# A change to a kernel

A Trainium2 kernel in Tile for eight cores. Each change is traced through the code before it is run; then its result is given, and at the end why.

## The inputs

From the reference program:

~~~python
kernel_name = 'mk_adj_preln_d1_adj_768_a9e594'
def setup_float32(seed: int = 0):
    np.random.seed(seed)
    _w = jnp.asarray
    def _rec_inputs():
        import jax
        import jax.numpy as jnp
        _gk = jax.random.key(0)
        x = -0.0004039 + 1 * jax.random.normal(jax.random.fold_in(_gk, 1), (128, 64, 768), jnp.float32)
        _a = jax.random.bernoulli(jax.random.fold_in(_gk, 2), 0.0625, (128, 64, 64))
        _a = jnp.logical_or(_a, jnp.swapaxes(_a, -1, -2))
        _a = jnp.logical_or(_a, jnp.eye(64, dtype=bool))
        _af = _a.astype(jnp.float32)
        adj = _af
        return x, adj
    x, adj = _rec_inputs()
    def _L0_gnn_setup():
        import jax, jax.numpy as jnp
        import numpy as np
        B, S, H, L = (32, 512, 768, 2)
        def _layer_norm(z, a, b, eps=0.001):
            mu = jnp.mean(z, axis=-1, keepdims=True)
            sigma = jnp.std(z, axis=-1, keepdims=True, ddof=1)
            return (z - mu) / (sigma + eps) * a + b
        key = jax.random.key(0)
        ks = jax.random.split(key, 6)
        hidden_state = jax.random.normal(ks[0], (B, S, H), dtype=jnp.float32)
        adjacency_matrix = (jax.random.uniform(ks[1], (B, S, S)) < 0.2).astype(jnp.float32)
        W_left = 0.05 * jax.random.normal(ks[2], (L, H, H), dtype=jnp.float32)
        W_right = 0.05 * jax.random.normal(ks[3], (L, H, H), dtype=jnp.float32)
        W_lin = 0.05 * jax.random.normal(ks[4], (L, H, H), dtype=jnp.float32)
        b_lin = jnp.zeros((L, H), dtype=jnp.float32)
        ln_a = jnp.ones((L, H), dtype=jnp.float32)
        ln_b = jnp.zeros((L, H), dtype=jnp.float32)
        return {'hidden_state': hidden_state, 'adjacency_matrix': adjacency_matrix, 'W_left': W_left, 'W_right': W_right, 'W_lin': W_lin, 'b_lin': b_lin, 'ln_a': ln_a, 'ln_b': ln_b}
    _L0_gnn_all = _L0_gnn_setup()
    _L0_gnn_in = {k: v for k, v in _L0_gnn_all.items() if k in ('W_left', 'W_right', 'W_lin', 'b_lin', 'ln_a', 'ln_b', )}
    del _L0_gnn_all
    return {
        "x": x,
        "adj": adj,
        "L0_gnn_W_left": _L0_gnn_in["W_left"],
        "L0_gnn_W_right": _L0_gnn_in["W_right"],
        "L0_gnn_W_lin": _L0_gnn_in["W_lin"],
        "L0_gnn_b_lin": _L0_gnn_in["b_lin"],
        "L0_gnn_ln_a": _L0_gnn_in["ln_a"],
        "L0_gnn_ln_b": _L0_gnn_in["ln_b"],
    }
def setup_inputs():
    return {k: jnp.asarray(v).astype(jnp.bfloat16) for k, v in setup_float32(0).items()}
~~~

## The kernel

This version passes the check below.

~~~python
import math
from contextlib import ExitStack
from concourse import bass, mybir
from concourse.libnrt import (
    PhysicalAddress,
    get_dma_mask_from_physical,
    logical_to_physical_core_id,
)
from concourse.masks import make_identity
BF = mybir.dt.bfloat16
F32 = mybir.dt.float32
ACT = mybir.ActivationFunctionType
ALU = mybir.AluOpType
P = 128
D = 768
KC = 6
S = 64
NT = 8
VIA_DRAM = {0, 1, 2, 3}
SPLIT_FROM = 5
N_WARM = 9
def input_shard_spec():
    s = ("core_a", "core_b", "hbm")
    return {"x": (s, None, None), "adj": (s, None, None)}
def kernel(tc, ins, outs):
    nc = tc.nc
    x = ins["x"][:, :, :].rearrange("b s d -> (b s) d").rearrange("(t p) d -> p t d", p=P)
    adj = ins["adj"]
    wl_d, wr_d, wn_d = (ins["L0_gnn_" + k] for k in ("W_left", "W_right", "W_lin"))
    b_d, a_d, lb_d = (ins["L0_gnn_" + k] for k in ("b_lin", "ln_a", "ln_b"))
    out_v = (
        outs[0][:, :, :]
        .rearrange("b s d -> (b s) d")
        .rearrange("(r t p) d -> p r t d", r=8, p=P)
    )
    temper = 1.0 / math.sqrt(D)
    with (
        tc.sbuf_pool(name="const", bufs=1) as cp,
        tc.sbuf_pool(name="work", bufs=2) as wp,
        tc.psum_pool(name="pbig", bufs=4) as pbig,
        tc.psum_pool(name="pq", bufs=3) as pq,
        tc.psum_pool(name="pu", bufs=1) as pu,
        tc.tile_pool(name="dram", bufs=1, space=bass.MemoryType.DRAM) as dp,
    ):
        warm = cp.tile([P, 2], F32, name="warm")
        nc.vector.memset(warm[:], 0.0)
        nc.scalar.activation(warm[:], warm[:], ACT.Exp)
        ident = cp.tile([P, P], BF, name="ident")
        make_identity(nc, ident[:])
        dummy = cp.tile([P, 512], BF, name="dummy")
        nc.vector.memset(dummy[:], 0.0)
        half = cp.tile([P, 1], F32, name="half")
        nhalf = cp.tile([P, 1], F32, name="nhalf")
        nc.gpsimd.memset(half[:], 0.5)
        nc.gpsimd.memset(nhalf[:], -0.5)
        xt = cp.tile([P, NT, D], BF, name="xt")
        wq = [cp.tile([P, 2, KC, D], BF, name=f"wq{l}") for l in range(2)]
        wt = [cp.tile([P, KC, D], BF, name=f"wt{l}") for l in range(2)]
        ws = [cp.tile([P, 2, 4, 3, 384], BF, name=f"ws{l}") for l in range(2)]
        def load_w(dst, src):
            nc.sync.dma_start(out=dst, in_=src.rearrange("(c p) h -> p c h", p=P))
        def load_wt(l):
            nc.sync.dma_start_transpose(out=wt[l][:], in_=wn_d[l])
        adj_t = cp.tile([P, 4, P], BF, name="adj_t")
        adj_n = cp.tile([P, NT, S], BF, name="adj_n")
        lnrow = cp.tile([2 * KC, P], BF, name="lnrow")
        bias_bc = cp.tile([P, 2, D], BF, name="bias_bc")
        a1_bc = cp.tile([P, D], BF, name="a1_bc")
        b1_bc = cp.tile([P, D], BF, name="b1_bc")
        def bcast(ap):
            return ap.unsqueeze(0).to_broadcast([P, D])
        for t in range(2):
            nc.sync.dma_start(out=xt[:, t, :], in_=x[:, t, :])
        load_w(wq[0][:, 0, :, :384], wl_d[0][:, :384])
        load_w(wq[0][:, 0, :, 384:], wl_d[0][:, 384:])
        load_w(wq[0][:, 1], wr_d[0])
        nc.sync.dma_start(out=xt[:, 2:4, :], in_=x[:, 2:4, :])
        adj_r = adj[:, :, :].rearrange("(a m) i j -> a i m j", a=2)
        adj_nr = adj[:, :, :].rearrange("(t a) j i -> a j t i", a=2)
        load_wt(0)
        for a in range(2):
            nc.sync.dma_start(
                out=adj_t[a * S : (a + 1) * S].rearrange("i g (b j) -> i (g b) j", b=2),
                in_=adj_r[a],
            )
        for a in range(2):
            nc.sync.dma_start(out=adj_n[a * S : (a + 1) * S], in_=adj_nr[a])
        nc.sync.dma_start(out=xt[:, 4:, :], in_=x[:, 4:, :])
        def first_stats(ts):
            res = []
            for t in ts:
                mv = wp.tile([P, 2], F32, name="mv0", bufs=4)
                st = wp.tile([P, 2, 6], F32, name="st0")
                for j in range(2):
                    nc.vector.bn_stats(st[:, j, :], xt[:, t, j * 384 : (j + 1) * 384])
                nc.vector.bn_aggr(mv[:], st[:])
                rs = wp.tile([P, 1], F32, name="rs0", bufs=4)
                nc.vector.tensor_scalar_add(rs[:], mv[:, 1:2], 1e-5)
                nc.gpsimd.tensor_tensor(rs[:], rs[:], nhalf[:], op=ALU.pow)
                res.append((t, mv, rs))
            return res
        def first_shift(stats):
            res = []
            for t, mv, rs in stats:
                nm = wp.tile([P, 1], F32, name="nm0", bufs=4)
                nc.vector.scalar_tensor_tensor(
                    nm[:], mv[:, 0:1], -1.0, rs[:], op0=ALU.mult, op1=ALU.mult
                )
                res.append((t, rs, nm))
            return res
        def first_relu(t, rs, nm):
            h = wp.tile([P, D], BF, name="h0", bufs=2)
            nc.scalar.activation(h[:], xt[:, t, :], ACT.Relu, bias=nm[:], scale=rs[:])
            return h
        def head_norms():
            mv = [wp.tile([P, 2], F32, name="mv0", bufs=4) for _ in range(2)]
            st = [wp.tile([P, 2, 6], F32, name="st0") for _ in range(2)]
            rs = [wp.tile([P, 1], F32, name="rs0", bufs=4) for _ in range(2)]
            h = [wp.tile([P, D], BF, name="h0", bufs=2) for _ in range(2)]
            dg = [wp.tile([P, P], BF, name="dg", bufs=2) for _ in range(2)]
            def bn(t, j):
                nc.vector.bn_stats(st[t][:, j, :], xt[:, t, j * 384 : (j + 1) * 384])
            def center(t):
                nc.vector.bn_aggr(mv[t][:], st[t][:])
                nc.vector.tensor_scalar_add(rs[t][:], mv[t][:, 1:2], 1e-5)
                nc.gpsimd.tensor_tensor(rs[t][:], rs[t][:], nhalf[:], op=ALU.pow)
                nc.vector.tensor_scalar(
                    h[t][:], xt[:, t, :], mv[t][:, 0:1], 0.0, op0=ALU.subtract, op1=ALU.max
                )
            def diag(t):
                nc.vector.tensor_scalar_mul(dg[t][:], ident[:], rs[t][:])
            bn(0, 0)
            bn(0, 1)
            center(0)
            bn(1, 0)
            diag(0)
            bn(1, 1)
            yield h[0], dg[0]
            center(1)
            diag(1)
            yield h[1], dg[1]
        def head_flip(h, dg, hT, pool, name):
            for i in range(3):
                c0 = 2 * i
                pt = pool.tile([P, 512], F32, name=name)
                for c in range(2):
                    nc.tensor.matmul(
                        pt[:, c * P : (c + 1) * P],
                        h[:, (c0 + c) * P : (c0 + c + 1) * P],
                        dg[:],
                        start=True,
                        stop=True,
                    )
                dst = hT[:, c0 : c0 + 2]
                src = pt[:, :256].rearrange("p (c t) -> p c t", c=2)
                if i == 1:
                    nc.vector.tensor_copy(dst, src)
                else:
                    nc.scalar.copy(dst, src)
        def dma_flip(h, hT):
            nc.sync.dma_start_transpose(out=hT, in_=h[:])
        adjT = cp.tile([P, NT, S], BF, name="adjT")
        mask = cp.tile([P, NT, 2, S], BF, name="mask")
        lnT = cp.tile([P, 2 * KC], F32, name="lnT")
        def masks():
            pt = pq.tile([P, 512], F32, name="q")[:].bitcast(BF)
            for g in range(4):
                nc.tensor.transpose(pt[:, g * P : (g + 1) * P], adj_t[:, g, :], ident[:])
            ln = pt[:, 4 * P : 4 * P + 2 * KC]
            nc.tensor.transpose(ln, lnrow[:], ident[: 2 * KC, : 2 * KC])
            nc.vector.tensor_copy(
                adjT[:].rearrange("p (a g) i -> p g a i", a=2),
                pt[:, : 4 * P].rearrange("p (g a i) -> p g a i", g=4, a=2),
            )
            nc.vector.tensor_copy(lnT[:], ln)
            for b in range(2):
                r = slice(b * S, (b + 1) * S)
                nc.gpsimd.affine_select(
                    out=mask[r, :, 1, :], in_=adjT[r], pattern=[[0, NT], [-1, S]],
                    compare_op=ALU.is_ge, fill=0.0, base=0, channel_multiplier=1,
                )
                nc.gpsimd.affine_select(
                    out=mask[r, :, 0, :], in_=adj_n[r], pattern=[[0, NT], [1, S]],
                    compare_op=ALU.is_gt, fill=0.0, base=0, channel_multiplier=-1,
                )
        cnt = {"hl": 0, "et": 0}
        def q_part(l, hT, ps, b, sides):
            v = ps[:].rearrange("p (m a s i) -> p m a s i", m=2, a=2, s=2)
            for s in sides:
                for m in range(2):
                    c = (2 * b + m) * P
                    for k in range(KC):
                        nc.tensor.matmul(
                            v[:, m, :, s, :],
                            wq[l][:, 1 - s, k, c : c + P],
                            hT[:, k, :].rearrange("p (a i) -> p a i", a=2),
                            start=k == 0,
                            stop=k == KC - 1,
                        )
        def q_evac(q, ps, b, dve=False):
            dst = q[:, b * 512 : (b + 1) * 512]
            if dve:
                nc.vector.tensor_copy(dst, ps[:])
            else:
                nc.scalar.copy(dst, ps[:])
        def q_bank(l, hT, q, b, dve=False):
            ps = pq.tile([P, 512], F32, name="q")
            q_part(l, hT, ps, b, (1, 0))
            q_evac(q, ps, b, dve)
        def weight_sum(l, w, i, k, eng):
            def blk(o, c):
                return wq[l][:, w, 3 * c + k, o * 384 : (o + 1) * 384]
            d = ws[l][:, w, :, k, :]
            a, b, op = (
                (blk(1, 0), blk(1, 1), ALU.add),
                (d[:, 0], blk(0, 0), ALU.subtract),
                (blk(0, 0), blk(1, 0), ALU.subtract),
                (blk(0, 1), d[:, 1], ALU.subtract),
            )[i]
            eng.tensor_tensor(d[:, i], a, b, op=op)
        def weight_sum_all(l, w, i, eng):
            v = wq[l][:, w].rearrange("p (c k) (o x) -> p o c k x", c=2, o=2)
            d = ws[l][:, w]
            a, b, op = (
                (v[:, 1, 0], v[:, 1, 1], ALU.add),
                (d[:, 0], v[:, 0, 0], ALU.subtract),
                (v[:, 0, 0], v[:, 1, 0], ALU.subtract),
                (v[:, 0, 1], d[:, 1], ALU.subtract),
            )[i]
            eng.tensor_tensor(d[:, i], a, b, op=op)
        def token_sums(hs, eng):
            tt = wp.tile([P, 4, 3, P], BF, name="tt", bufs=2)
            lo = [h[:, 0:3, :] for h in hs]
            hi = [h[:, 3:6, :] for h in hs]
            eng.tensor_tensor(tt[:, 0], lo[1], lo[0], op=ALU.subtract)
            eng.tensor_tensor(tt[:, 1], hi[1], tt[:, 0], op=ALU.subtract)
            eng.tensor_tensor(tt[:, 3], hi[0], tt[:, 1], op=ALU.subtract)
            eng.tensor_tensor(tt[:, 2], hi[1], lo[1], op=ALU.subtract)
            return tt
        class Wino:
            def __init__(self, l, w, hs, tt, qs, pool, name):
                self.l, self.w, self.hs, self.tt, self.qs = l, w, hs, tt, qs
                self.x, self.y, self.v = (
                    pool.tile([P, 512], F32, name=name)[:, :384] for _ in range(3)
                )
            def a(self, o, c):
                return wq[self.l][:, self.w, 3 * c : 3 * c + 3, o * 384 : (o + 1) * 384]
            def s(self, i):
                return ws[self.l][:, self.w, i]
            def b(self, c, t):
                return self.hs[t][:, 3 * c : 3 * c + 3, :]
            def mm(self, dst, a, b, first=True):
                for m in range(3):
                    for k in range(3):
                        nc.tensor.matmul(
                            dst[:, m * P : (m + 1) * P],
                            a[:, k, m * P : (m + 1) * P],
                            b[:, k, :],
                            start=first and m == 0 and k == 0,
                            stop=m == 2 and k == 2,
                            skip_group_check=not first,
                        )
            def put(self, o, t, a, b):
                dst = self.qs[t][:].rearrange("p (c a s i) -> p c a s i", c=KC, a=2, s=2)
                shape = dict(m=3, a=2)
                nc.vector.tensor_tensor(
                    dst[:, 3 * o : 3 * o + 3, :, 1 - self.w, :],
                    a.rearrange("p (m a i) -> p m a i", **shape),
                    b.rearrange("p (m a i) -> p m a i", **shape),
                    op=ALU.add,
                )
            def keep(self):
                kept = wp.tile([P, 384], F32, name="kept", bufs=4)
                nc.scalar.copy(kept[:], self.x)
                return kept[:]
            def p1(self):
                self.mm(self.x, self.a(0, 0), self.b(0, 0))
                self.u1 = self.keep()
            def p2(self):
                self.mm(self.y, self.a(0, 1), self.b(1, 0))
            def put11(self):
                self.put(0, 0, self.u1, self.y)
            def p4(self):
                self.mm(self.v, self.a(1, 1), self.tt[:, 3])
            def p6(self):
                self.mm(self.x, self.s(1), self.tt[:, 1], False)
            def keep2(self):
                self.u2 = self.keep()
            def p5(self):
                self.mm(self.y, self.s(0), self.tt[:, 0])
            def p7(self):
                self.mm(self.x, self.s(2), self.tt[:, 2], False)
                self.u3 = self.keep()
            def put2(self):
                self.put(1, 1, self.u3, self.y)
                self.put(1, 0, self.u3, self.v)
            def p3(self):
                self.mm(self.y, self.s(3), self.b(1, 1), False)
                self.put(0, 1, self.u2, self.y)
        def hlin_mm(l, hT, j, ks=range(KC), ps=None):
            if ps is None:
                ps = pbig.tile([P, 512], F32, name="big")
            for k in ks:
                nc.tensor.matmul(
                    ps[:, :384],
                    hT[:, k, :],
                    wt[l][:, k, j * 384 : (j + 1) * 384],
                    start=k == 0,
                    stop=k == KC - 1,
                )
            return ps
        def hlin_add(l, ps, ht, j):
            r = slice(j * 384, (j + 1) * 384)
            nc.vector.tensor_tensor(ht[:, r], ps[:, :384], bias_bc[:, l, r], op=ALU.add)
        def hlin_half(l, hT, ht, j):
            hlin_add(l, hlin_mm(l, hT, j), ht, j)
        def hlin_new():
            ht = hlins[cnt["hl"] % 4]
            cnt["hl"] += 1
            return ht
        def hlin_of(l, hT):
            ht = hlin_new()
            for j in range(2):
                hlin_half(l, hT, ht, j)
            return ht
        def u_of(ts, hTs, qs):
            for i in range(len(ts)):
                qv = qs[i][:].rearrange("p (k a c) -> p k a c", k=KC, a=2)
                for k in range(KC - 1, -1, -1):
                    for a in range(2):
                        for h in range(2):
                            r = slice(a * S + h * 32, a * S + h * 32 + 32)
                            c = slice(h * 32, h * 32 + 96)
                            nc.tensor.matmul(
                                up[r, i, c],
                                hTs[i][:, k, r],
                                qv[:, k, a, c],
                                start=k == KC - 1,
                                stop=k == 0,
                            )
            return up[:].rearrange("p t (s i) -> p t s i", s=2)
        def softmax_of(ts, up, between=None):
            e = exp_of(ts, up)
            if between:
                between()
            return weights_of(ts, e)
        def exp_of(ts, up):
            return exp_act(ts, exp_in(ts, up))
        def exp_in(ts, up):
            n = len(ts)
            um = wp.tile([P, 2, 2, S], F32, name="um")
            nc.vector.tensor_tensor(
                um[:, :n], up[:, :n], mask[:, ts[0] : ts[0] + n], op=ALU.mult
            )
            us = wp.tile([P, 2, S], F32, name="us")
            nc.vector.tensor_tensor(us[:, :n], um[:, :n, 0, :], um[:, :n, 1, :], op=ALU.add)
            return us
        def exp_act(ts, us):
            n = len(ts)
            e = wp.tile([P, 2, S], BF, name="e")
            nc.scalar.activation(e[:, :n], us[:, :n], ACT.Exp, scale=temper)
            return e
        def weights_of(ts, e):
            res = []
            for i in range(len(ts)):
                et = ets[cnt["et"] % NE]
                cnt["et"] += 1
                for a in range(2):
                    r = slice(a * S, (a + 1) * S)
                    nc.vector.tensor_tensor(
                        et[r, a * S : (a + 1) * S], e[r, i], adjT[r, ts[i]], op=ALU.mult
                    )
                res.append(et)
            return res
        def ctx_stats(et, hl):
            st = wp.tile([P, 2, 6], F32, name="st")
            mv = wp.tile([P, 2], F32, name="mv", bufs=4)
            sm = wp.tile([P, 1], F32, name="sm", bufs=4)
            sg = wp.tile([P, 1], F32, name="sg", bufs=4)
            pss = [None, None]
            for j in (1, 0):
                pss[j] = pbig.tile([P, 512], F32, name="big")
                nc.tensor.matmul(
                    pss[j][:, : 384 + j],
                    et[:],
                    hl[:, j * 384 : (j + 1) * 384 + j],
                    start=True,
                    stop=True,
                )
                nc.vector.bn_stats(st[:, j, :], pss[j][:, :384])
            nc.vector.bn_aggr(mv[:], st[:])
            nc.gpsimd.tensor_tensor(sg[:], mv[:, 1:2], half[:], op=ALU.pow)
            nc.vector.tensor_scalar(
                sm[:], pss[1][:, 384:385], 1e-10, 1e-3, op0=ALU.add, op1=ALU.mult
            )
            return pss, mv, sm, sg
        def ctx_scale(stt):
            pss, mv, sm, sg = stt
            nc.vector.scalar_tensor_tensor(
                sm[:], sg[:], math.sqrt(D / (D - 1)), sm[:], op0=ALU.mult, op1=ALU.add
            )
            rs = wp.tile([P, 1], F32, name="rs", bufs=4)
            nc.vector.reciprocal(rs[:], sm[:])
            return rs
        def ctx_shift(stt, rs):
            nm = wp.tile([P, 1], F32, name="nm", bufs=4)
            nc.vector.scalar_tensor_tensor(
                nm[:], stt[1][:, 0:1], -1.0, rs[:], op0=ALU.mult, op1=ALU.mult
            )
            return nm
        def ctx_scale_shift(stt):
            rs = ctx_scale(stt)
            return rs, ctx_shift(stt, rs)
        def ctx_norm(stt, rs, nm):
            nt = wp.tile([P, D], BF, name="n", bufs=4)
            for j in (1, 0):
                nc.scalar.activation(
                    nt[:, j * 384 : (j + 1) * 384], stt[0][j][:, :384], ACT.Identity,
                    bias=nm[:], scale=rs[:],
                )
            return nt
        def relu_ln(raw, hT2):
            for k in range(KC):
                nc.scalar.activation(
                    hT2[:, k, :], raw[:, k, :], ACT.Relu,
                    bias=lnT[:, KC + k : KC + k + 1], scale=lnT[:, k : k + 1],
                )
        def final_mul(nt):
            nc.vector.tensor_tensor(nt[:], nt[:], a1_bc[:], op=ALU.mult)
        def final_bias(nt, eng=nc.vector):
            eng.tensor_tensor(nt[:], nt[:], b1_bc[:], op=ALU.add)
        def final_add(t, nt):
            o = cp.tile([P, D], BF, name=f"o{t}")
            nc.vector.scalar_tensor_tensor(
                o[:], nt[:], 0.0, xt[:, t, :], op0=ALU.max, op1=ALU.add
            )
            return o[:]
        def final_relu(nt):
            nc.scalar.activation(nt[:], nt[:], ACT.Relu)
        def final_sum(t, nt):
            o = cp.tile([P, D], BF, name=f"o{t}")
            nc.vector.tensor_tensor(o[:], nt[:], xt[:, t, :], op=ALU.add)
            return o[:]
        def final(t, nt):
            final_mul(nt)
            final_bias(nt)
            return final_add(t, nt)
        def fast_scale(stt, halves=(0, 1)):
            pss, mv = stt[0], stt[1]
            t1 = wp.tile([P, D], F32, name="fa", bufs=1)
            for j in halves:
                r = slice(j * 384, (j + 1) * 384)
                nc.vector.scalar_tensor_tensor(
                    t1[:, r], pss[j][:, :384], mv[:, 0:1], a1_bc[:, r],
                    op0=ALU.subtract, op1=ALU.mult,
                )
            return t1, ctx_scale(stt)
        def fast_out(t, t1, rs, c0, w):
            r = slice(c0, c0 + w)
            t2 = wp.tile([P, w], BF, name=f"fb{w}", bufs=2)
            o = cp.tile([P, w], BF, name=f"o{t}_{c0}")
            nc.vector.scalar_tensor_tensor(
                t2[:], t1[:, r], rs[:], b1_bc[:, r], op0=ALU.mult, op1=ALU.add
            )
            nc.vector.scalar_tensor_tensor(
                o[:], t2[:], 0.0, xt[:, t, r], op0=ALU.max, op1=ALU.add
            )
            return o[:]
        hT1 = [wp.tile([P, KC, 2 * P], BF, name="hT", bufs=6) for _ in range(4)]
        hT2 = [None] * 4
        def view(hTs, t):
            return hTs[t // 2][:, :, (t % 2) * P : (t % 2 + 1) * P]
        PIECES = [(t, 0, D) for t in range(NT - 1)] + [(NT - 1, 0, 384), (NT - 1, 384, 384)]
        rooms = [
            [wq[0][:].rearrange("p a k d -> p (a k d)"), 0],
            [ws[0][:].rearrange("p a i k d -> p (a i k d)"), 0],
            [wt[0][:].rearrange("p k d -> p (k d)"), 0],
        ]
        parts = []
        n_sems = 0
        for i, (t, _, w) in enumerate(PIECES):
            split = [(1, 3), (4, 4)] if t >= SPLIT_FROM else [(1, 7)]
            row = []
            for r0, nr in split:
                if t in VIA_DRAM:
                    slots = dp.tile([nr, P, w], BF, name=f"recv{i}_{r0}")[:]
                else:
                    for room in rooms:
                        if room[1] + nr * w <= room[0].shape[-1]:
                            break
                    slots = room[0][:, room[1] : room[1] + nr * w]
                    slots = slots.rearrange("p (r w) -> p r w", w=w)
                    room[1] += nr * w
                row.append((r0, nr, slots, n_sems))
                n_sems += 1
            parts.append(row)
        cell = {}
        def open_exchange(stack):
            cell["cc"] = stack.enter_context(
                tc.collective(
                    replica_groups=[list(range(8))],
                    shared_outs=[part[2] for row in parts for part in row],
                    sems=n_sems,
                )
            )
        def send(t, j, o):
            cc = cell["cc"]
            p = t + j
            _, c0, w = PIECES[p]
            via = t in VIA_DRAM
            for arm in tc.SwitchCoreId([mybir.EngineType.Pool, mybir.EngineType.SP], n=256):
                rank = arm.logical % 8
                root = logical_to_physical_core_id(arm.logical - rank, arm.node_id_4)
                if rank == 0:
                    nc.sync.dma_start(out=out_v[:, 0, t, c0 : c0 + w], in_=o)
                    for r0, nr, slots, sem in parts[p]:
                        total = 0
                        for r in range(r0, r0 + nr):
                            src = logical_to_physical_core_id(arm.logical + r, arm.node_id_4)
                            total += bin(get_dma_mask_from_physical(src % 128, root)).count("1")
                        cc.wait_entry_barrier(synchronizes=[slots])
                        cc.wait_inc(cc.sems[sem], total, acquire=[slots])
                        nc.sync.dma_start(
                            out=out_v[:, r0 : r0 + nr, t, c0 : c0 + w],
                            in_=slots.rearrange("r p f -> p r f") if via else slots,
                        )
                else:
                    pa = PhysicalAddress.from_phys(root)
                    r0, _, slots, sem = [q for q in parts[p] if q[0] <= rank][-1]
                    cc.remote_dma(
                        slots[rank - r0] if via else slots[:, rank - r0, :],
                        o,
                        remote_sem=cc.sems[sem],
                        pid=pa.pnc,
                        routing_id=pa.rid,
                        dma_engine_mask=get_dma_mask_from_physical(int(arm) % 128, root),
                    )
        def new_q():
            return wp.tile([P, 2 * KC * P], BF, name="q", bufs=4)
        with tc.manual_schedule(
            engines={
                mybir.EngineType.PE,
                mybir.EngineType.Pool,
                mybir.EngineType.DVE,
                mybir.EngineType.Activation,
                mybir.EngineType.SP,
            }
        ), ExitStack() as stack:
            up = pu.tile([P, 2, 2 * S], F32, name="u")
            nc.vector.memset(up[:], 0.0)
            pw = pbig.tile([P, 512], F32, name="big")
            for _ in range(N_WARM):
                nc.tensor.matmul(pw[:], dummy[:, :P], dummy[:], start=True, stop=True)
            heads = head_norms()
            NE = 4
            ets = [cp.tile([P, P], BF, name=f"et{i}") for i in range(NE)]
            hlins = [cp.tile([P, D + 1], BF, name=f"hl{i}") for i in range(4)]
            for t in ets:
                nc.gpsimd.memset(t[:], 0.0)
            for t in hlins:
                nc.gpsimd.memset(t[:, D : D + 1], 1.0)
            prev = stats = None
            todo = [[(w, i, k) for i in (0, 1, 3, 2) for k in range(3)] for w in range(2)]
            def jobs(n, w):
                for _ in range(n):
                    if todo[w]:
                        weight_sum(1, *todo[w].pop(0), (nc.gpsimd, nc.vector)[w])
            for ui in range(6):
                l, g = divmod(ui, 4)
                ts = [2 * g, 2 * g + 1]
                hs = [view(hT1 if l == 0 else hT2, t) for t in ts]
                qs = [new_q() for _ in ts]
                steps = []
                if ui == 0:
                    first = next(heads)
                    head_flip(*first, hs[0], pq, "q")
                    banks = [pq.tile([P, 512], F32, name="q") for _ in range(3)]
                    q_part(0, hs[0], banks[0], 0, (1,))
                    second = next(heads)
                    q_part(0, hs[0], banks[1], 1, (1,))
                    head_flip(*second, hs[1], pbig, "big")
                    q_part(0, hs[0], banks[2], 2, (1,))
                    nc.gpsimd.dma_start(out=bias_bc[:, 0, :], in_=bcast(b_d[0]))
                    nc.gpsimd.dma_start(out=lnrow[0:KC], in_=a_d[0].rearrange("(c p) -> c p", p=P))
                    nc.gpsimd.dma_start(out=lnrow[KC:], in_=lb_d[0].rearrange("(c p) -> c p", p=P))
                    banks += [pbig.tile([P, 512], F32, name="big") for _ in range(3)]
                    for b in range(3):
                        q_part(0, hs[1], banks[3 + b], b, (1,))
                    for b in range(6):
                        q_part(0, hs[b // 3], banks[b], b % 3, (0,))
                        q_evac(qs[b // 3], banks[b], b % 3)
                        if b == 1:
                            fs = first_stats([2, 3])
                    for f in first_shift(fs):
                        dma_flip(first_relu(*f), view(hT1, f[0]))
                    for i in (0, 1, 2):
                        weight_sum_all(0, 0, i, nc.vector)
                elif ui < 5:
                    left = Wino(l, 0, hs, tt, qs, pq, "q")
                    left.p1()
                    left.p2()
                    left.put11()
                    if ui == 1:
                        fs = first_stats([4, 5])
                        for k in range(3):
                            weight_sum(0, 1, 2, k, nc.gpsimd)
                    left.p4()
                    if stats:
                        nts = [ctx_norm(stats[0], sc[0], sh[0])]
                        us = exp_in(prev[1], uv)
                    else:
                        prev = (*prev[:2], weights_of(prev[1], e), prev[3])
                    if ui == 2:
                        fs += first_stats([7])
                    left.p6()
                    left.p5()
                    left.keep2()
                    if stats:
                        nts.append(ctx_norm(stats[1], sc[1], sh[1]))
                        e = exp_act(prev[1], us)
                        prev = (*prev[:2], weights_of(prev[1], e), prev[3])
                    right = Wino(l, 1, hs, tt, qs, pbig, "big")
                    right.p1()
                    right.p2()
                    right.put11()
                    if ui < 3:
                        fs = first_shift(fs)
                    left.p7()
                    left.put2()
                    if ui < 3:
                        for f in fs:
                            dma_flip(first_relu(*f), view(hT1, f[0]))
                    right.p4()
                    if ui == 1:
                        weight_sum_all(0, 1, 3, nc.vector)
                    else:
                        jobs(3, 1)
                    if stats:
                        raw = wp.tile([P, KC, 2 * P], BF, name="raw", bufs=1)
                        for k in range(2):
                            dma_flip(nts[k], raw[:, :, k * P : (k + 1) * P])
                    right.p6()
                    right.keep2()
                    right.p5()
                    left.p3()
                    if ui == 1:
                        fs = first_stats([6])
                        tt = token_sums([view(hT1, 4), view(hT1, 5)], nc.gpsimd)
                    else:
                        jobs(2, 0)
                    hl0 = hlin_new()
                    ps = hlin_mm(l, hs[0], 0)
                    hlin_add(l, ps, hl0, 0)
                    if ui > 1:
                        nxt = hT1 if ui < 3 else hT2
                        g = (ui + 1) % 4
                        tt = token_sums([view(nxt, 2 * g + k) for k in range(2)], nc.gpsimd)
                    right.p7()
                    ps = hlin_mm(l, hs[0], 1, ps=pq.tile([P, 512], F32, name="q"))
                    right.put2()
                    hlin_add(l, ps, hl0, 1)
                    right.p3()
                    if ui > 1:
                        jobs(3, 1)
                    hl1 = hlin_new()
                    ps = hlin_mm(l, hs[1], 0, ps=pq.tile([P, 512], F32, name="q"))
                    hlin_add(l, ps, hl1, 0)
                    stats = [ctx_stats(*p) for p in zip(prev[2], prev[3])]
                    jobs(4 if ui == 1 else 2, 0)
                    ps = hlin_mm(l, hs[1], 1, ps=pq.tile([P, 512], F32, name="q"))
                    hlin_add(l, ps, hl1, 1)
                    hls = [hl0, hl1]
                    if ui > 1:
                        hT2[ui - 2] = wp.tile([P, KC, 2 * P], BF, name="hT", bufs=6)
                        relu_ln(raw, hT2[ui - 2])
                    uv = u_of(ts, hs, qs)
                    sc, sh = zip(*[ctx_scale_shift(x_) for x_ in stats])
                    ets_ = None
                else:
                    nts = [ctx_norm(stats[0], sc[0], sh[0])]
                    us = exp_in(prev[1], uv)
                    e = exp_act(prev[1], us)
                    nts.append(ctx_norm(stats[1], sc[1], sh[1]))
                    prev = (*prev[:2], weights_of(prev[1], e), prev[3])
                    raw = wp.tile([P, KC, 2 * P], BF, name="raw", bufs=1)
                    for k in range(2):
                        dma_flip(nts[k], raw[:, :, k * P : (k + 1) * P])
                    hls = [hlin_new() for _ in range(2)]
                    def hl_half(i, j, pool, name):
                        ps = hlin_mm(l, hs[i], j, ps=pool.tile([P, 512], F32, name=name))
                        hlin_add(l, ps, hls[i], j)
                    hl_half(0, 0, pq, "q")
                    hl_half(0, 1, pq, "q")
                    s0 = ctx_stats(prev[2][0], prev[3][0])
                    hl_half(1, 0, pq, "q")
                    s1 = ctx_stats(prev[2][1], prev[3][1])
                    left = Wino(l, 0, hs, tt, qs, pq, "q")
                    left.p1()
                    sc0 = ctx_scale_shift(s0)
                    nts = [ctx_norm(s0, *sc0)]
                    left.p2()
                    left.p4()
                    left.put11()
                    sc1 = ctx_scale_shift(s1)
                    left.p6()
                    left.keep2()
                    left.p5()
                    nts.append(ctx_norm(s1, *sc1))
                    final_mul(nts[0])
                    final_bias(nts[0])
                    open_exchange(stack)
                    right = Wino(l, 1, hs, tt, qs, pbig, "big")
                    right.p1()
                    final_relu(nts[0])
                    right.p2()
                    right.put11()
                    left.p7()
                    left.put2()
                    send(prev[1][0], 0, final_sum(prev[1][0], nts[0]))
                    right.p4()
                    right.p6()
                    right.keep2()
                    final_mul(nts[1])
                    final_bias(nts[1])
                    right.p5()
                    left.p3()
                    final_relu(nts[1])
                    right.p7()
                    hl_half(1, 1, pq, "q")
                    right.put2()
                    right.p3()
                    send(prev[1][1], 0, final_sum(prev[1][1], nts[1]))
                    hT2[3] = wp.tile([P, KC, 2 * P], BF, name="hT", bufs=6)
                    uv = u_of(ts, hs, qs)
                    ets_ = softmax_of(ts, uv)
                    relu_ln(raw, hT2[3])
                if ui == 0:
                    load_w(wq[1][:, 0], wl_d[1])
                    load_w(wq[1][:, 1], wr_d[1])
                if ui == 1:
                    load_wt(1)
                if ui == 2:
                    nc.gpsimd.dma_start(out=bias_bc[:, 1, :], in_=bcast(b_d[1]))
                    nc.gpsimd.dma_start(out=a1_bc[:], in_=bcast(a_d[1]))
                    nc.gpsimd.dma_start(out=b1_bc[:], in_=bcast(lb_d[1]))
                if ui == 0:
                    hl0 = hlin_new()
                    for j in range(2):
                        hlin_half(0, hs[0], hl0, j)
                        if j == 0:
                            masks()
                        weight_sum_all(0, 1, j, nc.vector)
                    for k in range(3):
                        weight_sum(0, 0, 3, k, nc.gpsimd)
                    uv = u_of(ts, hs, qs)
                    us = exp_in(ts, uv)
                    hl1 = hlin_new()
                    hls = [hl0, hl1]
                    hlin_half(0, hs[1], hl1, 0)
                    tt = token_sums([view(hT1, 2), view(hT1, 3)], nc.vector)
                    hlin_half(0, hs[1], hl1, 1)
                    e = exp_act(ts, us)
                    ets_ = None
                prev = (l, ts, ets_, hls)
            pend = list(zip(prev[1], prev[2], prev[3]))
            late = []
            for t in range(4, NT):
                h = view(hT2, t)
                q = new_q()
                hl = hlin_new()
                q_bank(1, h, q, 0)
                if len(pend) > 1:
                    q_bank(1, h, q, 1)
                stats = [ctx_stats(et, hl_) for _, et, hl_ in pend]
                for args in late:
                    send(*args)
                late = []
                if t == NT - 1:
                    f6 = fast_scale(stats[0])
                    q_bank(1, h, q, 1)
                    send(6, 0, fast_out(6, *f6, 0, D))
                    q_bank(1, h, q, 2)
                    ps1 = hlin_mm(1, h, 1, range(3))
                    uv = u_of([t], [h], [q])
                    hlin_mm(1, h, 1, range(3, KC), ps1)
                    ps0 = hlin_mm(1, h, 0)
                    ets_ = softmax_of([t], uv, lambda: hlin_add(1, ps1, hl, 1))
                    hlin_add(1, ps0, hl, 0)
                else:
                    sc, sh = zip(*[ctx_scale_shift(x_) for x_ in stats])
                    if len(pend) == 1:
                        q_bank(1, h, q, 1)
                    if len(pend) > 1:
                        nt = ctx_norm(stats[0], sc[0], sh[0])
                        q_bank(1, h, q, 2)
                    else:
                        q_bank(1, h, q, 2)
                        nt = ctx_norm(stats[0], sc[0], sh[0])
                    ps0 = hlin_mm(1, h, 0, ps=pq.tile([P, 512], F32, name="q"))
                    uv = u_of([t], [h], [q])
                    hlin_add(1, ps0, hl, 0)
                    def between():
                        final_mul(nt)
                        final_bias(nt)
                    ets_ = softmax_of([t], uv, between)
                    ps1 = hlin_mm(1, h, 1, ps=pq.tile([P, 512], F32, name="q"))
                    hlin_add(1, ps1, hl, 1)
                    send(pend[0][0], 0, final_add(pend[0][0], nt))
                    if len(pend) > 1:
                        nt = ctx_norm(stats[1], sc[1], sh[1])
                        late.append((pend[1][0], 0, final(pend[1][0], nt)))
                pend = [(t, ets_[0], hl)]
            s7 = ctx_stats(pend[0][1], pend[0][2])
            t1, rs = fast_scale(s7, (0,))
            nm = ctx_shift(s7, rs)
            n1 = wp.tile([P, 384], BF, name="n1", bufs=1)
            nc.scalar.activation(n1[:], s7[0][1][:, :384], ACT.Identity, bias=nm[:], scale=rs[:])
            send(7, 0, fast_out(7, t1, rs, 0, 384))
            r = slice(384, D)
            nc.vector.tensor_tensor(n1[:], n1[:], a1_bc[:, r], op=ALU.mult)
            nc.vector.tensor_tensor(n1[:], n1[:], b1_bc[:, r], op=ALU.add)
            o = cp.tile([P, 384], BF, name="o7_1")
            nc.vector.scalar_tensor_tensor(
                o[:], n1[:], 0.0, xt[:, 7, r], op0=ALU.max, op1=ALU.add
            )
            send(7, 1, o[:])
~~~

## The check

Each version is built for the chip and then run in the instruction-level simulator with its race detector on. The run must end, and the outputs must be finite and agree with the reference within bounds. A version can fail by a data race, a semaphore race, a deadlock, NaN or inf, wrong values, a read of memory that it has not written, or a refusal by the build. The simulator fills memory that was never written with NaN and refuses most reads of bytes that still belong to an earlier tile. Tile gives a tile its slot at its first write; tiles of one tag take their slots in the order in which the code first writes them, while other ready work may be reordered; a deadlock over slots is found when the kernel is built.

## Change 1, to the kernel above

~~~diff
--- before.py
+++ after.py
@@ -691,49 +691,47 @@
                         hlin_add(l, ps, hls[i], j)
                     hl_half(0, 0, pq, "q")
                     hl_half(0, 1, pq, "q")
+                    hl_half(1, 0, pq, "q")
                     s0 = ctx_stats(prev[2][0], prev[3][0])
-                    hl_half(1, 0, pq, "q")
-                    s1 = ctx_stats(prev[2][1], prev[3][1])
                     left = Wino(l, 0, hs, tt, qs, pq, "q")
                     left.p1()
-                    sc0 = ctx_scale_shift(s0)
-                    nts = [ctx_norm(s0, *sc0)]
                     left.p2()
                     left.p4()
+                    sc0 = ctx_scale_shift(s0)
                     left.put11()
-                    sc1 = ctx_scale_shift(s1)
+                    nts = [ctx_norm(s0, *sc0)]
+                    s1 = ctx_stats(prev[2][1], prev[3][1])
                     left.p6()
                     left.keep2()
                     left.p5()
+                    sc1 = ctx_scale_shift(s1)
+                    left.p7()
                     nts.append(ctx_norm(s1, *sc1))
-                    final_mul(nts[0])
-                    final_bias(nts[0])
-                    open_exchange(stack)
                     right = Wino(l, 1, hs, tt, qs, pbig, "big")
                     right.p1()
-                    final_relu(nts[0])
                     right.p2()
+                    left.put2()
                     right.put11()
-                    left.p7()
-                    left.put2()
-                    send(prev[1][0], 0, final_sum(prev[1][0], nts[0]))
+                    open_exchange(stack)
                     right.p4()
                     right.p6()
                     right.keep2()
-                    final_mul(nts[1])
-                    final_bias(nts[1])
                     right.p5()
+                    right.p7()
                     left.p3()
-                    final_relu(nts[1])
-                    right.p7()
+                    final_mul(nts[0])
                     hl_half(1, 1, pq, "q")
                     right.put2()
                     right.p3()
-                    send(prev[1][1], 0, final_sum(prev[1][1], nts[1]))
+                    final_bias(nts[0])
+                    final_relu(nts[0])
+                    h4 = view(hT2, 4)
+                    q4 = new_q()
+                    q_bank(1, h4, q4, 0)
+                    send(prev[1][0], 0, final_sum(prev[1][0], nts[0]))
                     hT2[3] = wp.tile([P, KC, 2 * P], BF, name="hT", bufs=6)
                     uv = u_of(ts, hs, qs)
                     ets_ = softmax_of(ts, uv)
-                    relu_ln(raw, hT2[3])
                 if ui == 0:
                     load_w(wq[1][:, 0], wl_d[1])
                     load_w(wq[1][:, 1], wr_d[1])
@@ -766,11 +764,19 @@
             late = []
             for t in range(4, NT):
                 h = view(hT2, t)
-                q = new_q()
                 hl = hlin_new()
-                q_bank(1, h, q, 0)
                 if len(pend) > 1:
+                    q = q4
                     q_bank(1, h, q, 1)
+                    q_bank(1, h, q, 2)
+                    relu_ln(raw, hT2[3])
+                    final_mul(nts[1])
+                    final_bias(nts[1])
+                    final_relu(nts[1])
+                    send(1, 0, final_sum(1, nts[1]))
+                else:
+                    q = new_q()
+                    q_bank(1, h, q, 0)
                 stats = [ctx_stats(et, hl_) for _, et, hl_ in pend]
                 for args in late:
                     send(*args)
@@ -792,7 +798,6 @@
                         q_bank(1, h, q, 1)
                     if len(pend) > 1:
                         nt = ctx_norm(stats[0], sc[0], sh[0])
-                        q_bank(1, h, q, 2)
                     else:
                         q_bank(1, h, q, 2)
                         nt = ctx_norm(stats[0], sc[0], sh[0])
~~~

### Trace

Step 1. Hunks in order.
- Branch `ui == 5`: `hl_half(1, 0)` moves before `s0`, and `s1` moves after `left.put11`. This touches PSUM tags `q` (3 banks) and `big` (4 banks), and SBUF tags `st`, `mv`, `sm`, `sg`, `rs`, `nm`, `n`.
- `left.p7` moves before `right.p1`, `left.put2` before `right.put11`, and `right.p7` before `left.p3`. This touches tag `kept` (4 slots) and the banks x, y, v.
- `open_exchange` moves later. The final ops of tile 0 move to the end of the branch; those of tile 1 go into the loop.
- New names are `h4` and `q4`, with bank 0 of token tile 4 computed before `u_of`. `relu_ln(raw, hT2[3])` leaves the branch.
- Loop, t=4: `q = q4`, banks 1 and 2, `relu_ln`, the final ops on `nts[1]`, `send(1, ...)`. The later `q_bank(1, h, q, 2)` is removed. For t=5..7, `new_q` and bank 0 stay.

Step 2. Do the new names have data? `h4 = view(hT2, 4)` takes `hT2[4 // 2]`, columns 0..127. `hT2[2]` is assigned when `ui - 2 == 2`, at ui=4, and filled there by `relu_ln(raw, hT2[ui - 2])`. `q4` is a bf16 SBUF tile of 1536 columns. Bank 0 fills 0..511, and banks 1 and 2 at t=4 fill 512..1535. The t=4 `u_of` reads all 1536 after all three evacuations, so dropping the third call further down loses nothing.

Step 3. Does another trip lose a bank? At t=5 and t=6 `len(pend)` is 1: `new_q`, bank 0, then bank 1 under `if len(pend) == 1`, then bank 2 in the else. At t=7 bank 0 comes first, then 1 and 2 in the `NT - 1` branch. Each q is complete.

Step 4. Tag `q` in SBUF, 4 slots. ui=4 used two, both last read by that trip's `u_of`. ui=5 writes two through the `put` calls, and `q4` needs a third, free since ui=4. The t=5 tile is fourth. The first write of `q4` now precedes the ui=5 `u_of`, but it does not need that call's tiles released.

Step 5. Is `hT2[3]` written before use? Its readers are t=6 and t=7. `relu_ln` now runs at t=4. `raw` was filled by the two `dma_flip` calls of ui=5 and has one buffer, but no later `raw` tile is created, so its bytes stay. The hT tag has 6 slots. Four `hT1` tiles plus `hT2[0]` and `hT2[1]` fill them, `hT2[2]` replaces `hT1[0]`, and `hT2[3]` replaces `hT1[1]`, dead since ui=1. No other hT tile is first written in between.

Step 6. Wino values. Left: x holds P1, copied to u1. y holds P2, consumed by `put11`. v gets p4. x accumulates p6 and `keep2` copies u2; p5 restarts y; x accumulates p7, copied to u3. `put2` reads u3, y, v, then `p3` adds to y and `put(0, 1, self.u2, self.y)` closes. In the new text `keep2` still precedes `p7`, and `put2` still precedes `p3`. Right has `put11` before `p5`, `keep2` before `p7`, `put2` before `p3`. The formulas hold. Each of x, y, v owns a bank, so a start flag elsewhere does not clear their written bits.

Step 7. Tag `kept`. New first writes: left u1, u2, u3, right u1, u2, u3. Right u2 can use left u1's slot, released by `left.put11`. Could right u3 block? Left u2 lives until the put in `left.p3`, now written after `right.p7`. Left u3 is released by `left.put2` and right u1 by `right.put11`, both earlier, so a free slot exists. Even if right u3 had to take left u2's slot, the Scalar copy would wait for a Vector put, which needs the `left.p3` matmuls and `left.put2`. The matmuls follow `right.p7` on TensorE and need nothing from that copy, so no circle arises.

Step 8. PSUM tag `q`, 3 banks: hl(0,0), hl(0,1), hl(1,0), then left x, y, v, then hl(1,1), then bank 0 of q4, then banks 1 and 2. Left x waits for the first `hlin_add`, which Vector reaches before the `s0` statistics. hl(1,1) needs one of x, y, v: x's last read is the u3 copy, much earlier. Bank 0 finds v (last read in `left.put2`) or y (`left.p3`) free. Banks 1 and 2 wait only for `hlin_add` of hl(1,1) and Scalar evacuations already queued.

Step 9. PSUM tag `big`, 4 banks. `s0` takes two and `s1` two, after the ui=4 statistics were read by the two `ctx_norm` calls at the top. Right x and y use the `s0` banks, free after `ctx_norm(s0)`; right v uses one from `s1`, free after `ctx_norm(s1)`, written before `right.p1`. At t=4 four statistics banks are wanted: the `s1` ones are free and right's end with `right.put2` and `right.p3`, all earlier.

Step 10. Engine queues for a circle. Scalar: u1, norm s0, u2, u3, norm s1, right u1, u2, u3, `final_relu`, q4 copy. Norm s0 needs Vector's `ctx_scale_shift(s0)`, which sits before `left.put11` and needs only the GpSimd `pow` and `s0`. `left.p6` needs u1 read; `left.p5` needs `put11`, whose inputs are u1 and `left.p2`. u3 needs `left.p7`, which needs u2; norm s1 needs `sc1`, queued on Vector after `s1`. Vector's `left.put2` needs u3, p5 and p4, all earlier. The edges all run forward.

Step 11. Final path of tiles 0 and 1. `final_mul(nts[0])`, `final_bias`, `final_relu`, `final_sum` keep their order. `nts[1]` is n-tag tile four of that group; the next `ctx_norm` at t=4 comes after `final_sum(1, nts[1])`, and the tag has 4 slots, with the two transposed tiles oldest. `prev[1]` in ui=5 was `[0, 1]`, so the literal 1 names the same tile. `a1_bc` and `b1_bc` were loaded at ui=2.

Step 12. The exchange. `open_exchange` still precedes `send(0)`. The shared SBUF rooms `wq[0]`, `ws[0]`, `wt[0]` were last read in layer 0, ending at ui=3, so a later entry cannot free them too early. Sends go 0, 1, 2, then 3 via `late`, then 4..7. The semaphore of each part and its `total` are untouched. Could GpSimd stall in a circle? A peer's `send(1)` sits before the `pow` in the t=4 `ctx_stats`, but every core runs `open_exchange` before its first `send`, so a circle there is not likely. The root's SP wait for tile 0 holds no later load: the last `dma_flip` precedes it. How the collective places its signals is not printed.

Step 13. Rings `hlins` and `ets`, 4 each. `hl_half(1, 0)` writes ui=5's second buffer while `s0` and `s1` read ui=4's pair. At t=4 the buffer taken is ui=4's first, read by `s0`'s matmuls long before. The `ets` order is unchanged, since `softmax_of(ts, uv)` stays last in the branch.

Step 14. Legality and space: no new tag, no new operand kind. Every moved GpSimd compute op works on SBUF.

Step 15. Weighing: nothing found reads stale bytes or closes a cycle. The riskiest new access is the right u3 copy written before left u2's last read; `left.put2` and `right.put11`, both earlier, free slots for it. The next is the late `relu_ln`, safe because `raw` has no successor and t=6 is its first consumer. The forecast is that the version should pass.

Verdict before the run: it passes the check (chance of passing: 88 in 100).

### Result

The version passed the check.

## Why change 1 passed

A near version deadlocked:

~~~text
concourse.bass_interp.DeadlockException: Deadlock detected!
Tile big_1879 (needed by I-1912, InstMatmult from kernel.py::255) is waiting for a slot of tag 'big' (without tag= or offset=, a tile's tag is its name) of pool 'pbig' (bufs=4); all of that tag's slots are held by big_1854, big_1857, big_1867, big_1870.
If the tiles on a line above must be live at the same time, raise bufs= for their tag or give some of them another tag.
Core 0, ins I-1913, InstMatmult from kernel.py::255 deadlocked waiting for instruction I-1912, InstMatmult from kernel.py::255 to start in instruction I-1913
[cut]
~~~

From that version to this one:

~~~diff
--- before.py
+++ after.py
@@ -694,28 +694,28 @@
                     hl_half(1, 0, pq, "q")
                     s0 = ctx_stats(prev[2][0], prev[3][0])
-                    s1 = ctx_stats(prev[2][1], prev[3][1])
                     left = Wino(l, 0, hs, tt, qs, pq, "q")
-                    right = Wino(l, 1, hs, tt, qs, pbig, "big")
                     left.p1()
                     left.p2()
                     left.p4()
+                    sc0 = ctx_scale_shift(s0)
                     left.put11()
-                    right.p1()
-                    sc0 = ctx_scale_shift(s0)
-                    right.p2()
-                    right.put11()
+                    nts = [ctx_norm(s0, *sc0)]
+                    s1 = ctx_stats(prev[2][1], prev[3][1])
                     left.p6()
                     left.keep2()
+                    left.p5()
                     sc1 = ctx_scale_shift(s1)
-                    left.p5()
+                    left.p7()
+                    nts.append(ctx_norm(s1, *sc1))
+                    right = Wino(l, 1, hs, tt, qs, pbig, "big")
+                    right.p1()
+                    right.p2()
+                    left.put2()
+                    right.put11()
+                    open_exchange(stack)
                     right.p4()
-                    left.p7()
-                    nts = [ctx_norm(s0, *sc0)]
-                    left.put2()
-                    open_exchange(stack)
                     right.p6()
                     right.keep2()
                     right.p5()
-                    nts.append(ctx_norm(s1, *sc1))
                     right.p7()
                     left.p3()
~~~

The tight place is tag `big`: `bufs=4`, and the two banks of `s0` plus the two of `s1` fill it. `right` can first write a bank only after a `ctx_norm` has read one. That rule is in the code and in the message.

In the near version `right.p1()` stood before `left.p7()`, and `nts = [ctx_norm(s0, *sc0)]` stood after it. `tc.manual_schedule` keeps TensorE's matmuls in the order written, so `left.p7` sat behind `right.p1`. The copy inside `left.p7` (`self.u3 = self.keep()`) needs those matmuls, and on the Scalar queue, which `tc.manual_schedule` keeps in the order written too, `ctx_norm(s0)` sat behind that copy. `right.p1` needed the bank that `ctx_norm(s0)` would release, so the circle closed. A shorter circle was there as well: the copy `self.u1 = self.keep()` inside `right.p1` also stood ahead of `ctx_norm(s0)` on Scalar, so moving `left.p7` alone would not have freed it. The message says big_1879, needed by matmul I-1912, waits while big_1854, big_1857, big_1867 and big_1870 hold all four slots. It does not name their owners, but the numbers fit the code if tiles and instructions share one count. `ctx_stats` makes a tile, a matmul and a `bn_stats` per bank, which gives 1854 and 1857 for `s0` and 1867 and 1870 for `s1`. The three tiles of `left` are then 1876 to 1878, so 1879 is the x tile of `right`, and after `left.p1`, `left.p2`, `left.p4` and `left.put11` number 1912 is the first matmul of `right.p1`.

This version writes `nts = [ctx_norm(s0, *sc0)]` before `left.p6()`, and `nts.append(ctx_norm(s1, *sc1))` before `right.p1()`. Neither read needs a `right` matmul. All four banks can therefore be released, and `right` takes three. The other moves hold too: `kept` has room for the right u3 copy, and `raw` has no successor before the late `relu_ln`.

The trace in hindsight. Steps 9 and 10 decided it: step 9 gives right x and y the banks released by `ctx_norm(s0)` and v one from `s1`, and step 10 shows that norm s0 and norm s1 need nothing from `right`. That is the circle in which the near version stopped. Two details are inexact and change nothing. Step 9 says that at t=4 the `s1` banks are free, but right v has taken one of them, as the same step says; that one is free after `right.put2`. Step 13 says that `softmax_of(ts, uv)` stays last in the branch, but before the change `relu_ln(raw, hT2[3])` followed it; the order of `ets` is unchanged all the same. On the open doubt of step 12, the pass shows only that the collective's signals close no circle in the simulator, not where they are placed. Steps 4, 7 and 8 on the slots of `q` and `kept` are borne out in that no deadlock was found. No chip run is shown (not run).

To carry over. When work on a second accumulator group is interleaved with a first one, count the PSUM slots still held by earlier tiles, and check that the read releasing each slot is not queued, on an engine whose order `tc.manual_schedule` fixes, behind work that needs a later matmul.
